# A change to a kernel

A Trainium2 kernel in raw Bass. Each change is traced through the code before it is run; then its result is given, and at the end why.

## The inputs

From the reference program:

~~~python
kernel_name = 'mk_rec_standalone_d1_rec_r8_f56a24'
_drawn_inputs = setup_inputs
def setup_inputs(seed: int=0):
    np.random.seed(seed)
    _w = jnp.asarray
    def _rec_inputs():
        import jax
        import jax.numpy as jnp
        _rk = jax.random.key(seed)
        r_users = jax.random.randint(jax.random.fold_in(_rk, 1), (1024,), 19, 49991, jnp.int32)
        return r_users
    r_users = _rec_inputs()
    def _L0_rec_setup():
        import jax, jax.numpy as jnp
        import numpy as np
        NUM_USERS = 6250
        NUM_ITEMS = 12500
        N_NODES = NUM_USERS + NUM_ITEMS
        NNZ = 250000
        LATENT = 64
        MINI = 16
        N_LAYERS = 3
        BATCH = 1024
        def _propagate(all_emb, rows, cols, vals):
            acc = all_emb
            x = all_emb
            for _ in range(N_LAYERS):
                x = jax.ops.segment_sum(vals[:, None] * x[cols], rows, num_segments=N_NODES)
                acc = acc + x
            return acc / (N_LAYERS + 1)
        def _upsample_nearest(x):
            idx = jnp.arange(LATENT) * MINI // LATENT
            return x[:, idx]
        key = jax.random.key(seed)
        ks = jax.random.split(key, 10)
        return {'emb_user': 0.1 * jax.random.normal(ks[0], (NUM_USERS, LATENT), jnp.float32), 'emb_item': 0.1 * jax.random.normal(ks[1], (NUM_ITEMS, LATENT), jnp.float32), 'bias_user': jnp.zeros((NUM_USERS, 1), jnp.float32), 'bias_item': jnp.zeros((NUM_ITEMS, 1), jnp.float32), 'mm_emb_user': 0.1 * jax.random.normal(ks[2], (NUM_USERS, MINI), jnp.float32), 'mm_emb_item': 0.1 * jax.random.normal(ks[3], (NUM_ITEMS, MINI), jnp.float32), 'graph_vals': jax.random.uniform(ks[4], (NNZ,), jnp.float32) / 32.0, 'users': jax.random.randint(ks[5], (BATCH,), 0, NUM_USERS, jnp.int32), 'graph_rows': jax.random.randint(ks[6], (NNZ,), 0, N_NODES, jnp.int32), 'graph_cols': jax.random.randint(ks[7], (NNZ,), 0, N_NODES, jnp.int32)}
    _L0_rec_all = _L0_rec_setup()
    _L0_rec_in = {k: v for k, v in _L0_rec_all.items() if k in ('emb_user', 'emb_item', 'bias_user', 'bias_item', 'mm_emb_user', 'mm_emb_item', 'graph_vals', 'graph_rows', 'graph_cols')}
    del _L0_rec_all
    return {'r_users': r_users, 'L0_rec_emb_user': _L0_rec_in['emb_user'], 'L0_rec_emb_item': _L0_rec_in['emb_item'], 'L0_rec_bias_user': _L0_rec_in['bias_user'], 'L0_rec_bias_item': _L0_rec_in['bias_item'], 'L0_rec_mm_emb_user': _L0_rec_in['mm_emb_user'], 'L0_rec_mm_emb_item': _L0_rec_in['mm_emb_item'], 'L0_rec_graph_vals': _L0_rec_in['graph_vals'], 'L0_rec_graph_rows': _L0_rec_in['graph_rows'], 'L0_rec_graph_cols': _L0_rec_in['graph_cols']}
def setup_inputs(seed=0):
    import zlib
    import numpy as np
    out = dict(_drawn_inputs(seed))
    spreads = {'L0_rec_bias_user': (0.0, 0.44), 'L0_rec_bias_item': (0.0, 0.1)}
    factors = {'L0_rec_emb_user': 8.0,
     'L0_rec_emb_item': 8.0,
     'L0_rec_mm_emb_user': 8.0,
     'L0_rec_mm_emb_item': 8.0,
     'L0_rec_graph_vals': 8.0}
    for name, (base, spread) in spreads.items():
        noise = np.random.default_rng([zlib.crc32(name.encode()), seed]).standard_normal(out[name].shape)
        drawn = base * np.exp(spread * noise) if base else spread * noise
        out[name] = jnp.asarray(drawn.astype(out[name].dtype))
    for name, factor in factors.items():
        out[name] = (out[name] * factor).astype(out[name].dtype)
    return out
~~~

## The kernel

This version passes the check below. Parts that the changes do not touch are left out, as marked.

~~~python
import itertools
from contextlib import ExitStack
import concourse.bass as bass
from concourse import mybir
FP32 = mybir.dt.float32
BF16 = mybir.dt.bfloat16
I32 = mybir.dt.int32
U16 = mybir.dt.uint16
U8 = mybir.dt.uint8
ALU = mybir.AluOpType
ACT = mybir.ActivationFunctionType
AX = mybir.AxisListType
P = 128
USERS, ITEMS, F, MINI = 6250, 12500, 64, 16
NODES = USERS + ITEMS
NNZ = 250000
BATCH = 1024
LAYERS = 3
TILES = -(-NODES // P)
LOG_N = 18
WIDE = (1 << LOG_N) // P
LOG_WIDE = LOG_N - 7
# ... lines 23 to 29 left out
BLOCK = 4
CHUNK = P * BLOCK
# ... lines 32 to 40 left out
MWIDE = 16 * ROWS_M
# ... lines 42 to 44 left out
CHUNKS = CHUNKS_M - CH0
BODIES = CHUNKS // 16
DUOS = CHUNKS // 2
# ... lines 48 to 63 left out
HROW = ROW // 2
assert POSTS % P == 0 and (POSTS // P) % 4 == 0
HG = 14
PAIRS = HG // 2
# ... lines 68 to 76 stand in the diff
I_TILES = (NODES // P) - UTILES
I_LAST = NODES - (NODES // P) * P
# ... lines 79 to 85 left out
NB = 500
MT = BATCH // P
def build(nc, users, emb_u, emb_i, bias_u, bias_i, mm_u, mm_i, vals, rows, cols, out):
# ... lines 89 to 97 left out
    with ExitStack() as ctx:
        def sb(name, shape, dt):
            return ctx.enter_context(nc.sbuf_tensor(name, shape, dt))
        def sem(name):
            return ctx.enter_context(nc.semaphore(name))
# ... lines 103 to 110 left out
        keys = [store[:, b * MWIDE:(b + 1) * MWIDE] for b in range(2)]
        loads = [store[:, (2 + b) * MWIDE:(3 + b) * MWIDE] for b in range(2)]
# ... lines 113 to 141 left out
        b_raw = ring[:, 0:1024]
        b_keys = ring[:, 1024:2048]
        greater = [ring[:, 5000 + b * 1024:6024 + b * 1024] for b in range(2)]
        bits_m = total[:, 0:MWIDE].bitcast(I32)
        lanes_b = total[:, MWIDE:MWIDE + MWIDE // 2].bitcast(BF16)
# ... lines 147 to 152 stand in the diff
        dflat = dparts[:, :, :, :].rearrange("p s k x -> p (s k x)")
        super_d = sb("super_d", [1, CHUNKS], I32)
        unit_off = ring[0:1, 3000:3000 + P * UCOLS].bitcast(I32)
        slot_off = sb("slot_off", [1, P * UCOLS], I32)
# ... lines 157 to 168 left out
        order_i = ring[:, 8304:8304 + CHUNKS].bitcast(I32)
# ... lines 170 to 175 left out
        high = [ring[:, 2064 + s * 512:2064 + (s + 1) * 512].bitcast(BF16).rearrange("p (u w) -> p u w", w=2 * F) for s in range(2)]
# ... lines 177 to 198 left out
        lane_i = sb("lane_i", [P, 1], I32)
        lane_f = sb("lane_f", [P, 3], FP32)
        late = sb("late", [P, 1], FP32)
        ident = sb("ident", [P, P], FP32)
        earlier = sb("earlier", [P, SUPERS], FP32)
        ones_f = sb("ones_f", [P, P], FP32)
        zeros = sb("zeros", [P, RUNS], FP32)
        nothing = sb("nothing", [P, 512], BF16)
# ... lines 207 to 216 stand in the diff
        unit_word = sb("unit_word", [P, UCOLS], I32)
        who = sb("who", [P, MT], I32)
        who_f = sb("who_f", [P, 4, MT], FP32)
# ... lines 220 to 224 left out
        psum = ctx.enter_context(nc.psum_tensor("psum", [P, 8, 512], FP32))
# ... lines 226 to 230 left out
        masks = [psum[:, 2 * b:2 * b + 2, :].rearrange("p a c -> p (a c)").bitcast(I32) for b in range(2)]
# ... lines 232 to 241 left out
        s_dve = sem("s_dve")
# ... lines 243 to 253 left out
        s_delta = sem("s_delta")
# ... lines 255 to 261 stand in the diff
        s_load = sem("s_load")
        s_ahead = sem("s_ahead")
        s_lturn = sem("s_lturn")
        s_turned = sem("s_turned")
# ... lines 266 to 332 left out
        def piece_of(n):
            return max(k + 1 for k, (a, b) in enumerate(PIECES) for _, t, m in batches[n] if t < b and a < t + m)
# ... lines 335 to 343 stand in the diff
            elif way == 2:
                cuts = ((0, MWIDE, 512 if bit == 9 else 1 << (bit - LOG_WIDE)),)
            else:
                cuts = ((0, MWIDE, 1 << WITHIN[bit]),)
            views = [of[:, a:b].rearrange("p (a w c) -> p a w c", w=2, c=c) for a, b, c in cuts]
            return [v[:, :, 0, :] for v in views], [v[:, :, 1, :] for v in views]
        def group(of, g):
            if g == 2:
                return [of[:, WIDE:MWIDE].rearrange("p (k o s) -> p o k s", o=2, s=HALF)]
            return [of[:, 0:WIDE].rearrange("p (o k s) -> p o k s", o=2, s=P)[:, :, :, g * HALF:(g + 1) * HALF]]
        def by_row(of, p):
            if p == 2 * HALF:
                return of[:, WIDE:MWIDE].rearrange("p (k o s) -> p s o k", o=2, s=HALF)
            s, n = (HALF + P0, HALF - P0) if p == P0 else (0, HALF)
            return of[:, 0:WIDE].rearrange("p (o k s) -> p s o k", o=2, s=P)[:, s:s + n, :, :]
# ... lines 359 to 370 stand in the diff
        KEY_M2 = KEY_HIGH + 6
# ... lines 372 to 375 left out
        LT_M1 = 4 * TURNS + 4
        LT_M2 = LT_M1 + 6
        LT_M3 = LT_M2 + 6
# ... lines 379 to 385 stand in the diff
        AT_LOW = (AT_M2 + len(MSTEPS_LOW)) % 2
        AT_M3 = 1 - AT_LOW
        AHEADS = SORT_STEPS + 1 + len(MSTEPS_HIGH) + len(MSTEPS_LOW)
        block = ctx.enter_context(nc.Block())
        @block.sync
        def _(sp):
# ... lines 392 to 471 left out
        def _(act):
            act.wait_ge(s_blank, 3)
            for a, b in ((0, EVEN_P), (EVEN_P, P - 1)):
                act.dma_start(vals_f[a:b, :], vals[a * T:b * T].rearrange("(p t) -> p t", t=T)).then_inc(s_vals, 16)
# ... lines 476 to 516 stand in the diff
            act.wait_ge(s_novals, 1)
            act.wait_ge(s_lturn, LT_M1)
            ahead_m(SORT_STEPS, AT_M1)
            for n in range(len(MSTEPS_HIGH)):
                ahead_m(SORT_STEPS + 2 + n, (AT_M1 + 1 + n) % 2)
            act.wait_ge(s_load, LOAD_HIGH)
            for b in range(6):
                act.wait_ge(s_turned, TN_M2 + 6 + b + 1)
                nc.scalar.activation(loads[AT_M2][:, b * 512:(b + 1) * 512], psum[:, 6 + b % 2, :], ACT.Copy).then_inc(s_lturn, 1)
            act.wait_ge(s_lturn, LT_M2)
            for n in range(len(MSTEPS_LOW)):
                ahead_m(LOAD_HIGH + n, (AT_M2 + n) % 2)
            act.wait_ge(s_load, LOAD_LOW)
# ... lines 530 to 542 left out
            for layer in range(LAYERS):
# ... lines 544 to 551 left out
                with act.Fori(0, BODIES) as i:
                    for n in range(16):
# ... lines 554 to 558 left out
                        for b in range(BLOCK):
                            of = msg[:, n, b // 2 * HROW + b % 2 * F:b // 2 * HROW + b % 2 * F + F]
# ... lines 561 to 621 left out
        def _(pool):
            pool.iota(iota_i[:, :], pattern=[[1, RUNS]], base=0, channel_multiplier=0).then_inc(s_const, 1)
            pool.iota(lane_i[:, :], pattern=[[1, 1]], base=0, channel_multiplier=1).then_inc(s_const, 1)
# ... lines 625 to 628 left out
            pool.iota(run_i.rearrange("p (r e) -> p r e", e=PAD), pattern=[[1, RUNS - 1], [0, PAD]], base=256,
# ... lines 630 to 656 stand in the diff
            for layer in range(LAYERS):
# ... lines 658 to 661 left out
                with pool.Fori(0, BODIES) as i:
                    for n in range(16):
                        h, c = n // 8, n % 8
                        pool.wait_ge(s_msg, i * 16 + (done + n + 17))
                        pool.sem_inc(s_pace, 1)
# ... lines 667 to 680 left out
        def _(dve):
            chain = [0]
            def link(ins):
                chain[0] += 1
                ins.then_inc(s_dve, 1)
                dve.wait_ge(s_dve, chain[0])
# ... lines 687 to 689 left out
            nc.vector.memset(loads[0][96:P, LAST_E:T], 0.0).then_inc(s_blank, 1)
# ... lines 691 to 698 left out
            dve.sem_inc(s_blank, 1)
            nc.vector.tensor_copy(lane_f[:, 0:1], lane_i[:, :])
# ... lines 701 to 725 stand in the diff
            link(nc.vector.tensor_scalar(bits_b, cols_i, 8, None, ALU.logical_shift_right))
            nc.vector.tensor_copy(row_b, bits_a)
            link(nc.vector.tensor_copy(col_b, bits_b))
            def hot_group(i, s, first):
                if not first:
                    dve.wait_ge(s_hotused, i * 2 + (s - 1))
                of = [b[:, bass.ds(i * (2 * HG) + s * HG, HG)].rearrange("p (g o c) -> p g o c", o=1, c=2) for b in (col_b, row_b)]
# ... lines 733 to 822 left out
            nc.vector.tensor_scalar(unit_word[:, :], unit_tile[:, :], float(TILES - 1), float(F),
                                    ALU.min, ALU.mult).then_inc(s_uword, 1)
# ... lines 825 to 831 left out
            nc.vector.scalar_tensor_tensor(who_i[:, 3, :], who_i[:, 1, :], float(UTILES), who_i[:, 2, :],
                                           ALU.mult, ALU.add).then_inc(s_whoidx, 1)
            dve.wait_ge(s_bias, 16)
            link(nc.vector.tensor_copy(bias_p[:, 0, :], bias_f[:, :]))
# ... lines 836 to 860 stand in the diff
                if n >= 2:
                    dve.wait_ge(s_load, n - 1)
                for a, b, m in zip(low, high, mask):
                    last = nc.vector.tensor_tensor(m, a, b, ALU.is_gt)
                last.then_inc(s_mask, 1)
# ... lines 866 to 871 left out
                last.then_inc(s_key, 1)
            def short_runs(v):
                if len(v.shape) > 3 or v.shape[2] < 512:
                    return v
# ... lines 876 to 951 stand in the diff
            n += 1
            def merge(n, j, way, keyed, at):
                low, high = merged(keys[at], j, way)
                at_m = itertools.accumulate([0] + [v.shape[1] * v.shape[2] for v in low])
# ... lines 956 to 962 stand in the diff
            for b in range(6):
                dve.wait_ge(s_turned, TN_M2 + b + 1)
                nc.vector.tensor_copy(keys[AT_M2][:, b * 512:(b + 1) * 512], psum[:, 6 + b % 2, :]).then_inc(s_key, 1)
# ... lines 966 to 968 left out
            dve.wait_ge(s_key, KEY_LOW)
# ... lines 970 to 984 left out
            for p, e, s in PIECE_P:
                to = slice((p - P0) * 16, (e - P0) * 16)
# ... lines 987 to 989 left out
                to = slice((p - P0) * 4, (e - P0) * 4)
                firsts = slice(0, 8, 4)
                last = nc.vector.tensor_copy(super_f[:, to].rearrange(of_rows, o=2, k=2), by_row(other_i, p)[0:1, :, :, firsts])
            link(last)
            link(nc.vector.tensor_scalar(super_f, super_f, 1.0, 0.0, ALU.subtract, ALU.max))
# ... lines 995 to 1001 stand in the diff
            dve.sem_inc(s_rhot, 1)
            dve.sem_inc(s_found, 2)
            dve.sem_inc(s_sent, 2)
            dve.sem_inc(s_msg, 16)
            dve.sem_inc(s_added, 2)
            dve.sem_inc(s_unit, 2)
            dve.sem_inc(s_add, 2)
            dve.sem_inc(s_digits, 2)
            offs = unit_off[:, :].rearrange("o (i u) -> o i u", u=IU)
            nc.vector.tensor_copy(first_off[:, :].rearrange("o (i u) -> o i u", u=1), offs[:, :, 0:1])
            nc.vector.tensor_tensor(slot_off[:, :].rearrange("o (i u) -> o i u", u=IU), offs,
                                    offs[:, :, 0:1].broadcast_to([1, P * UCOLS // IU, IU]), ALU.subtract).then_inc(s_slots, 1)
# ... lines 1014 to 1029 left out
            for layer in range(LAYERS):
# ... lines 1031 to 1038 left out
                def join(sent, d):
                    dve.wait_ge(s_sent, sent)
                    sums = psum[:, d % 2 * 2:d % 2 * 2 + 2, :].rearrange("p s (a e x f) -> p (s a) e f x", a=2, e=2, x=2)
                    nc.vector.tensor_reduce(msg_sums[:, d, :, :].rearrange("p a (e f) -> p a e f", f=F), sums, AX.X, ALU.add).then_inc(s_added, 1)
# ... lines 1043 to 1056 left out
                def refill(i, h, first):
# ... lines 1058 to 1062 left out
                    if layer == 0:
                        dve.sem_inc(s_dvepace, 1)
                    at = bass.ds(i * 16 + h * 8, 8)
                    nc.vector.tensor_copy(dring[:, h, :], dest_m[:, at])
                    nc.vector.tensor_copy(msg_lanes[:, h * 8:h * 8 + 8, :, :], lanes_m[:, at, :].rearrange("p s (a e) -> p s a e", e=2))
                    nc.vector.tensor_copy(vring[:, h, :].rearrange("p (s e) -> p s e", e=BLOCK), vals_m[:, at, :]).then_inc(s_ringed, 1)
                def send(i, first, final=False):
                    for h in range(2):
# ... lines 1071 to 1084 stand in the diff
                                refill(i, h, first)
                            if layer == 0 and j == 2 and not (final and h == 1):
# ... lines 1087 to 1114 left out
                def add(i, s, at_t):
# ... lines 1116 to 1168 left out
            nc.vector.tensor_copy(u3b[0:F, :], u3[0:F, :]).then_inc(s_u, 1)
        @block.tensor
# ... lines 1171 to 1176 stand in the diff
                    pe.wait_ge(s_hot, i * 2 + (s + 1))
                    by_super = hots[s][:, 0:split].rearrange("p (g v c) -> p g v c", g=PAIRS, c=2)
# ... lines 1179 to 1186 left out
            pe.matmul(ahead_p, earlier[0:SUPERS, :], blocks[:, 0:TILES], start=True, stop=True)
            pe.matmul(per_tile, ones_f[0:SUPERS, :], blocks[:, 0:TILES], start=True, stop=True).then_inc(s_perrow, 1)
# ... lines 1189 to 1220 stand in the diff
                        pe.wait_ge(s_key, key_from + b - 1)
                    else:
                        pe.wait_ge(s_lturn, load_from + b - 2 - keyed + 1)
# ... lines 1224 to 1229 stand in the diff
                room(b, KEY_SORTED, 6, 4 * TURNS)
                if b == 6:
                    pe.wait_ge(s_load, SORT_STEPS)
# ... lines 1233 to 1243 stand in the diff
            for b in range(12):
                room(b, KEY_HIGH, 6, LT_M1)
                if b == 6:
                    pe.wait_ge(s_load, LOAD_HIGH)
# ... lines 1248 to 1250 left out
                last.then_inc(s_turned, 1)
            pe.wait_ge(s_key, KEY_LOW)
            for b in range(12):
                room(b, KEY_LOW, 6, LT_M2)
                if b == 6:
                    pe.wait_ge(s_load, LOAD_LOW)
# ... lines 1257 to 1260 left out
            for layer in range(LAYERS):
# ... lines 1262 to 1281 left out
                def sums(i, final):
                    for n in range(16):
# ... lines 1284 to 1289 left out
                        for b in range(BLOCK):
                            for k in range(2):
                                of = hot[d % 2][:, k, n % 2 * CHUNK + b * P:n % 2 * CHUNK + (b + 1) * P]
# ... lines 1293 to 1312 left out
                with pe.Fori(0, ITERS // 2) as i:
                    for s in range(2):
                        it = layer * ITERS + s
                        _, at_u = nc.values_load_multi_w_load_instructions(
# ... lines 1317 to 1348 left out
            with pe.Fori(0, ITEMS // NB) as j:
                cols_j = bass.ds(j * NB, NB)
                for m in range(MT):
                    pe.wait_ge(s_sig, j * MT + (m + 1))
                    of, rows_m = psum[:, m, 0:NB], slice(m * P, (m + 1) * P)
# ... lines 1354 to 1361 left out
def kernel(**inputs):
# ... lines 1363 to 1368 left out
    for name in _INS:
# ... lines 1370 to 1373 left out
        args.append(nc.dram_tensor(name, a.shape, _mybir.dt.from_np(a.dtype), kind="ExternalInput").ap())
    args.append(nc.dram_tensor("out", (BATCH, ITEMS), _mybir.dt.float32, kind="ExternalOutput").ap())
# ... lines 1376 to 1378 left out
~~~

## The check

Each version is built for the chip and then run in the instruction-level simulator with its race detector on. The run must end, and the outputs must be finite and agree with the reference within bounds. A version can fail by a data race, a semaphore race, a deadlock, NaN or inf, wrong values, a read of memory that it has not written, or a refusal by the build. The simulator fills memory that was never written with NaN and refuses most reads of bytes that still belong to an earlier tile.

## Change 1, to the kernel above

~~~diff
--- before.py
+++ after.py
@@ -68,9 +68,23 @@
 HIST = T // HG
 assert HIST * HG == T and HIST % 2 == 0
 VALUES = TILES + 1
-PASSES = [(k, [j for j in range(k - 1, -1, -1) if j >= 9] if k > LOG_WIDE else [],
-           [j for j in range(k - 1, -1, -1) if j < 9 or k <= LOG_WIDE]) for k in range(1, LOG_N + 1)]
-WITHIN = {7: 0, 8: 1, 2: 2, 3: 3, 4: 4, 5: 5, 6: 6, 0: 7, 1: 8, 9: 9, 10: 10}
+PASSES = [(k, [j for j in range(k - 1, -1, -1) if j >= 7] if k > LOG_WIDE else [],
+           [j for j in range(k - 1, -1, -1) if j < 7 or k <= LOG_WIDE]) for k in range(1, LOG_N + 1)]
+PLACE_ONE = {9: 0, 10: 1, 0: 2, 1: 3, 2: 4, 3: 5, 4: 6, 5: 7, 6: 8, 7: 9, 8: 10}
+PLACE_TWO = {16: 0, 17: 1, 11: 2, 12: 3, 13: 4, 14: 5, 15: 6, 9: 7, 10: 8, 7: 9, 8: 10}
+STEPS, TURN = [], {}
+for pass_k, second_way, first_way in PASSES:
+    if second_way:
+        TURN[len(STEPS)] = "out"
+        STEPS += [(pass_k, j, 2) for j in second_way]
+        TURN[len(STEPS)] = "in"
+    STEPS += [(pass_k, j, 1) for j in first_way]
+SORT_STEPS = len(STEPS)
+TURNED = [sum(t <= n for t in TURN) for n in range(SORT_STEPS + 1)]
+AT = [(n + TURNED[n]) % 2 for n in range(SORT_STEPS + 1)]
+OWN_MASK = [t + 1 for t in TURN]
+SUBS = [n - sum(m < n for m in OWN_MASK) for n in range(SORT_STEPS + 1)]
+WITHIN = {2: 0, 3: 1, 4: 2, 5: 3, 6: 4, 7: 5, 8: 6, 0: 7, 1: 8}
 UTILES = -(-USERS // P)
 U_LANES = USERS - (UTILES - 1) * P
 I_FIRST = UTILES * P - USERS
@@ -147,6 +161,8 @@
         bits_r = total[:, 2 * MWIDE:2 * MWIDE + MWIDE // BLOCK].bitcast(I32).rearrange("p (c l) -> p c l", l=P)
         runs_b = total[:, 4608:4608 + MWIDE // BLOCK // 2].bitcast(BF16)
         vals_m = sb("vals_m", [P, CHUNKS, BLOCK], FP32)
+        signs = vals_m[:, 0:7 * P // BLOCK, :].rearrange("p c b -> p (c b)")
+        diagonals = vals_m[:, 7 * P // BLOCK:14 * P // BLOCK, :].rearrange("p c b -> p (c b)")
         lanes_m = sb("lanes_m", [P, CHUNKS, BLOCK], BF16)
         dest_m = sb("dest_m", [P, CHUNKS], I32)
         dparts = sb("dparts", [P, SUPERS, 2, PARTS], BF16)
@@ -207,10 +223,9 @@
         wide_lane = sb("wide_lane", [P, P, 8], BF16)
         turn_i = sb("turn_i", [P, 8], I32)
         gray_i = sb("gray_i", [P, 1], I32)
+        place_i = sb("place_i", [P, 2], I32)
         turn = sb("turn", [P, 8], FP32)
         back = sb("back", [P, 2], FP32)
-        rank_i = sb("rank_i", [P, 2], I32)
-        rank_f = sb("rank_f", [P, 2], FP32)
         edges = sb("edges", [P, 4], FP32)
         unit_no = sb("unit_no", [P, UCOLS], I32)
         unit_tile = sb("unit_tile", [P, UCOLS], FP32)
@@ -255,7 +270,10 @@
         s_dturn = sem("s_dturn")
         s_dparts = sem("s_dparts")
         s_key = sem("s_key")
-        s_flip = sem("s_flip")
+        s_diagonals = sem("s_diagonals")
+        s_signs = sem("s_signs")
+        s_signed = sem("s_signed")
+        s_ownmask = sem("s_ownmask")
         s_mask = sem("s_mask")
         s_flipped = sem("s_flipped")
         s_greater = sem("s_greater")
@@ -335,9 +353,17 @@
         def width(n):
             return sum(k for _, _, k in batches[n]) * P
         def pair(of, bit, way):
-            at = WITHIN[bit] if way == 1 or bit < LOG_WIDE else bit - LOG_WIDE
+            at = (PLACE_ONE if way == 1 else PLACE_TWO)[bit]
             v = of[:, 0:WIDE].rearrange("p (a w c) -> p a w c", w=2, c=1 << at)
             return [v[:, :, 0, :]], [v[:, :, 1, :]]
+        def bank_of(of, b):
+            return of[:, b * 512:(b + 1) * 512].rearrange("p (i q) -> p i q", q=4)
+        def bank_turned(b, way):
+            if way == "out":
+                return psum[:, 4 + b, :].rearrange("p (i q) -> p i q", q=4)
+            return psum[:, 4 + b, :].rearrange("p (q i) -> p i q", q=4)
+        def bank_natural(bank):
+            return bank.rearrange("p (q m z) -> p q z m", q=4, z=4)
         def merged(of, bit, way):
             if way == 2 and bit == 10:
                 cuts = ((0, WIDE, WIDE // 2), (WIDE, MWIDE, HALF))
@@ -359,12 +385,6 @@
         MSTEPS_HIGH = [16, 15, 14, 13, 12, 11, 10, 9]
         MSTEPS_LOW = [8, 7, 6, 5, 4, 3, 2, 1, 0]
         TURNS = 2 * (LOG_N - LOG_WIDE)
-        SORT_STEPS = sum(len(a) + len(b) for _, a, b in PASSES)
-        STRETCHES = [(sum(len(b) for k, a, b in PASSES if not a), True)]
-        for k, second_way, first_way in PASSES:
-            if second_way:
-                STRETCHES += [(len(second_way), True), (len(first_way), k < LOG_N)]
-        assert sum(n for n, _ in STRETCHES) == SORT_STEPS
         KEY_SORTED = SORT_STEPS + 4 * TURNS
         KEY_M1 = KEY_SORTED + 6
         KEY_HIGH = KEY_M1 + 2 + len(MSTEPS_HIGH)
@@ -379,7 +399,8 @@
         TN_M1 = 8 * TURNS
         TN_M2 = TN_M1 + 10
         TN_M3 = TN_M2 + 12
-        AT_SORTED = (SORT_STEPS + TURNS) % 2
+        AT_SORTED = AT[SORT_STEPS]
+        MASKS_SORTED = SUBS[SORT_STEPS]
         AT_M1 = 1 - AT_SORTED
         AT_HIGH = (AT_M1 + 1 + len(MSTEPS_HIGH)) % 2
         AT_M2 = 1 - AT_HIGH
@@ -476,41 +497,43 @@
             act.dma_start(vals_f[P - 1:P, 0:LAST_E], vals[(P - 1) * T:NNZ].rearrange("(p t) -> p t", p=1)).then_inc(s_vals, 16)
             act.dma_start(bias_f[:, :], bias_i.rearrange("(p n) -> p n", p=125)).then_inc(s_bias, 16)
             act.dma_start(who[:, :], users.rearrange("(p m) -> p m", m=MT)).then_inc(s_who, 16)
-            steps = turns = at = 0
-            def ahead():
-                if steps:
-                    act.wait_ge(s_load, steps)
+            def ahead(n):
+                if n:
+                    act.wait_ge(s_load, n)
                 else:
                     act.wait_ge(s_vals, 48)
                     act.wait_ge(s_blank, 4)
-                if turns:
-                    act.wait_ge(s_lturn, 4 * turns)
-                nc.scalar.activation(loads[1 - at][:, 0:WIDE], loads[at][:, 0:WIDE], ACT.Copy).then_inc(s_ahead, 1)
+                if TURNED[n]:
+                    act.wait_ge(s_lturn, 4 * TURNED[n])
+                nc.scalar.activation(loads[1 - AT[n]][:, 0:WIDE], loads[AT[n]][:, 0:WIDE], ACT.Copy).then_inc(s_ahead, 1)
             def mask_of(n):
-                act.wait_ge(s_greater, n + 1)
+                act.wait_ge(s_greater, SUBS[n] + 1)
                 if n >= 2:
                     act.wait_ge(s_load, n - 1)
-                nc.scalar.activation(masks[n % 2].bitcast(FP32), greater[n % 2], ACT.Relu).then_inc(s_mask, 1)
-            def bring():
-                act.wait_ge(s_load, steps)
+                nc.scalar.activation(masks[n % 2].bitcast(FP32), greater[SUBS[n] % 2], ACT.Relu).then_inc(s_mask, 1)
+            def bring_keys(n):
+                for b in range(2):
+                    act.wait_ge(s_turned, 8 * (TURNED[n] - 1) + b + 1)
+                    nc.scalar.activation(bank_of(keys[AT[n]], b), bank_turned(b, TURN[n]), ACT.Copy).then_inc(s_key, 1)
+            def bring_loads(n):
+                act.wait_ge(s_load, n)
                 for b in range(4):
-                    act.wait_ge(s_turned, 8 * turns + 4 + b + 1)
-                    nc.scalar.activation(loads[1 - at][:, b * 512:(b + 1) * 512], psum[:, 4 + b, :],
-                                         ACT.Copy).then_inc(s_lturn, 1)
-            for count, turn_after in STRETCHES:
-                mask_of(steps)
-                for n in range(count):
-                    ahead()
-                    steps, at = steps + 1, 1 - at
-                    if n + 1 < count:
-                        mask_of(steps)
-                if turn_after:
-                    bring()
-                    turns, at = turns + 1, 1 - at
+                    act.wait_ge(s_turned, 8 * (TURNED[n] - 1) + 4 + b + 1)
+                    nc.scalar.activation(bank_of(loads[AT[n]], b), bank_turned(b, TURN[n]), ACT.Copy).then_inc(s_lturn, 1)
+            mask_of(0)
+            for n in range(SORT_STEPS):
+                if n in TURN:
+                    bring_loads(n)
+                if TURN.get(n + 1) == "in":
+                    bring_keys(n + 1)
+                ahead(n)
+                if n + 1 < SORT_STEPS and n + 1 not in OWN_MASK:
+                    mask_of(n + 1)
             act.wait_ge(s_load, SORT_STEPS)
             for b in range(4):
                 act.wait_ge(s_turned, TN_M1 + 6 + b + 1)
-                nc.scalar.activation(loads[AT_M1][:, b * 512:(b + 1) * 512], psum[:, 6 + b % 2, :], ACT.Copy).then_inc(s_lturn, 1)
+                nc.scalar.activation(loads[AT_M1][:, b * 512:(b + 1) * 512].rearrange("p (q z m) -> p q z m", q=4, z=4),
+                                     bank_natural(psum[:, 6 + b % 2, :]), ACT.Copy).then_inc(s_lturn, 1)
             def ahead_m(n, at):
                 act.wait_ge(s_load, n)
                 nc.scalar.activation(loads[1 - at], loads[at], ACT.Copy).then_inc(s_ahead, 1)
@@ -630,27 +653,20 @@
                       channel_multiplier=256).then_inc(s_const, 1)
             pool.memset(edge_f, SENTINEL).then_inc(s_const, 1)
             pool.memset(blank, 0.0).then_inc(s_const, 1)
-            steps = turns = at = 0
-            def greater_of(j, way):
-                low, high = pair(keys[at], j, way)
-                if steps:
-                    pool.wait_ge(s_key, steps + 4 * turns)
-                if steps >= 2:
-                    pool.wait_ge(s_mask, steps - 1)
-                nc.gpsimd.tensor_tensor(greater[steps % 2].rearrange("p (a c) -> p a c", c=low[0].shape[2]), low[0], high[0],
+            def greater_of(n):
+                k, j, way = STEPS[n]
+                low, high = pair(keys[AT[n]], j, way)
+                if n:
+                    pool.wait_ge(s_key, n + 4 * TURNED[n])
+                if j == k - 1 and k <= LOG_WIDE:
+                    pool.wait_ge(s_flipped, k)
+                if SUBS[n] >= 2:
+                    pool.wait_ge(s_mask, SUBS[n] - 1)
+                nc.gpsimd.tensor_tensor(greater[SUBS[n] % 2].rearrange("p (a c) -> p a c", c=low[0].shape[2]), low[0], high[0],
                                         ALU.subtract).then_inc(s_greater, 1)
-            for k, second_way, first_way in PASSES:
-                if second_way:
-                    turns, at = turns + 1, 1 - at
-                    for j in second_way:
-                        greater_of(j, 2)
-                        steps, at = steps + 1, 1 - at
-                    turns, at = turns + 1, 1 - at
-                else:
-                    pool.wait_ge(s_flipped, k)
-                for j in first_way:
-                    greater_of(j, 1)
-                    steps, at = steps + 1, 1 - at
+            for n in range(SORT_STEPS):
+                if n not in OWN_MASK:
+                    greater_of(n)
             pool.wait_ge(s_bkeys, 1)
             pool.iota(order_i, pattern=[[P, CHUNKS]], base=(CH0 - SKIP) * P, channel_multiplier=0).then_inc(s_orders, 1)
             pool.wait_ge(s_zeroed, 64)
@@ -701,25 +717,28 @@
             nc.vector.tensor_copy(iota_r[:, :], iota_i[:, :])
             nc.vector.tensor_copy(iota_l[:, :], iota_i[:, 0:P])
             nc.vector.tensor_copy(value_no[:, :, :], iota_i[:, 0:VALUES].rearrange("p (v o) -> p v o", o=1).broadcast_to([P, VALUES, 2]))
-            nc.vector.tensor_scalar(gray_i[:, :], lane_i[:, :], 1, None, ALU.logical_shift_right)
-            nc.vector.tensor_scalar(rank_i[:, 0:1], lane_i[:, :], 2, None, ALU.logical_shift_right)
-            link(nc.vector.tensor_scalar(rank_i[:, 1:2], lane_i[:, :], 3, 5, ALU.bitwise_and, ALU.logical_shift_left))
+            nc.vector.tensor_scalar(place_i[:, 0:1], lane_i[:, :], 2, None, ALU.logical_shift_right)
+            link(nc.vector.tensor_scalar(place_i[:, 1:2], lane_i[:, :], 3, 5, ALU.bitwise_and, ALU.logical_shift_left))
+            link(nc.vector.tensor_tensor(place_i[:, 0:1], place_i[:, 0:1], place_i[:, 1:2], ALU.bitwise_or))
+            nc.vector.tensor_scalar(gray_i[:, :], place_i[:, 0:1], 1, None, ALU.logical_shift_right)
             nc.vector.tensor_scalar(ident[:, :], iota_l[:, :], lane_f[:, 0:1], None, ALU.is_equal)
             nc.vector.tensor_scalar(earlier[:, :], iota_l[:, 0:SUPERS], lane_f[:, 0:1], None, ALU.is_gt).then_inc(s_ready, 1)
             nc.vector.tensor_copy(wide_lane[:, :, :], iota_l[:, :].rearrange("p (l o) -> p l o", o=1).broadcast_to([P, P, 8]))
             nc.vector.tensor_scalar(lane_f[:, 1:2], lane_f[:, 0:1], float(P), None, ALU.add)
             nc.vector.tensor_scalar(late[:, :], lane_f[:, 0:1], float(SUPERS - 1), NEVER, ALU.is_equal, ALU.mult)
             nc.vector.tensor_scalar(edges[:, 0:1], lane_f[:, 0:1], 256.0, 256.0 + RUNS - 1, ALU.mult, ALU.add)
-            nc.vector.tensor_copy(rank_f[:, :], rank_i[:, :])
-            link(nc.vector.tensor_tensor(gray_i[:, :], gray_i[:, :], lane_i[:, :], ALU.bitwise_xor))
+            link(nc.vector.tensor_tensor(gray_i[:, :], gray_i[:, :], place_i[:, 0:1], ALU.bitwise_xor))
             for b in range(6):
                 nc.vector.tensor_scalar(turn_i[:, b:b + 1], gray_i[:, :], b, 1, ALU.logical_shift_right, ALU.bitwise_and)
-            nc.vector.tensor_scalar(turn_i[:, 6:7], lane_i[:, :], 6, 1, ALU.logical_shift_right, ALU.bitwise_and)
-            link(nc.vector.tensor_scalar(turn_i[:, 7:8], lane_i[:, :], 1, None, ALU.bitwise_and))
-            nc.vector.tensor_tensor(rank_f[:, 0:1], rank_f[:, 0:1], rank_f[:, 1:2], ALU.add)
+            nc.vector.tensor_scalar(turn_i[:, 6:7], place_i[:, 0:1], 6, 1, ALU.logical_shift_right, ALU.bitwise_and)
+            link(nc.vector.tensor_scalar(turn_i[:, 7:8], place_i[:, 0:1], 1, None, ALU.bitwise_and))
             link(nc.vector.tensor_scalar(turn[:, :], turn_i[:, :], -2.0, 1.0, ALU.mult, ALU.add))
             nc.vector.tensor_scalar(back[:, 0:1], turn[:, 7:8], -1.0, None, ALU.mult)
-            nc.vector.tensor_scalar(back[:, 1:2], turn[:, 6:7], -1.0, None, ALU.mult)
+            link(nc.vector.tensor_scalar(back[:, 1:2], turn[:, 6:7], -1.0, None, ALU.mult))
+            for b in range(7):
+                of = turn[:, b:b + 1] if b < 6 else back[:, 1:2]
+                last = nc.vector.tensor_scalar(diagonals[:, b * P:(b + 1) * P], ident[:, :], of, None, ALU.mult)
+            last.then_inc(s_diagonals, 1)
             dve.wait_ge(s_rows, 48)
             dve.wait_ge(s_cols, 48)
             nc.vector.tensor_scalar(bits_a, rows_i, 7, None, ALU.logical_shift_right)
@@ -836,25 +855,28 @@
             link(nc.vector.tensor_tensor(bias_r[:, :], bias_f[:, :], bias_p[:, 0, :], ALU.subtract))
             link(nc.vector.tensor_copy(bias_p[:, 1, :], bias_r[:, :]))
             nc.vector.tensor_tensor(bias_p[:, 2, :], bias_r[:, :], bias_p[:, 1, :], ALU.subtract).then_inc(s_biasp, 1)
-            steps = turns = at = 0
-            def flips(k):
-                of = keys[at][:, 0:WIDE]
+            dve.wait_ge(s_signs, 1)
+            for b in range(2):
+                last = nc.vector.tensor_copy(signs[:, b * 512:min((b + 1) * 512, 7 * P)], psum[:, 6 + b, 0:min(512, 7 * P - b * 512)])
+            last.then_inc(s_signed, 1)
+            dve.wait_ge(s_signed, 1)
+            def flips(k, n):
+                of = keys[AT[n]][:, 0:WIDE]
+                if n:
+                    dve.wait_ge(s_key, n + 4 * TURNED[n])
                 if k == 1:
                     v = pair(of, 1, 1)[1][0]
-                    link(nc.vector.tensor_scalar(v, v, -1.0, None, ALU.mult))
-                elif k <= LOG_WIDE - 1:
-                    s, t = sorted((WITHIN[k - 1], WITHIN[k]))
+                    last = nc.vector.tensor_scalar(v, v, -1.0, None, ALU.mult)
+                elif k < LOG_WIDE:
+                    s, t = sorted((PLACE_ONE[k - 1], PLACE_ONE[k]))
                     v = of.rearrange("p (a w b v c) -> p a w b v c", w=2, v=2, c=1 << s, b=1 << (t - s - 1))
                     nc.vector.tensor_scalar(v[:, :, 0, :, 1, :], v[:, :, 0, :, 1, :], -1.0, None, ALU.mult)
-                    link(nc.vector.tensor_scalar(v[:, :, 1, :, 0, :], v[:, :, 1, :, 0, :], -1.0, None, ALU.mult))
-                elif k == LOG_WIDE:
-                    one, two = of[:, 0:WIDE // 2], of[:, WIDE // 2:WIDE]
+                    last = nc.vector.tensor_scalar(v[:, :, 1, :, 0, :], v[:, :, 1, :, 0, :], -1.0, None, ALU.mult)
+                else:
+                    one, two = (v[0] for v in pair(of, LOG_WIDE - 1, 1))
                     nc.vector.tensor_scalar(one, one, turn[:, 7:8], None, ALU.mult)
-                    link(nc.vector.tensor_scalar(two, two, back[:, 0:1], None, ALU.mult))
-                elif k < LOG_N:
-                    nc.vector.tensor_scalar(of, of, turn[:, k - LOG_WIDE - 1:k - LOG_WIDE], None, ALU.mult).then_inc(s_flip, 1)
-                else:
-                    nc.vector.tensor_scalar(of, of, back[:, 1:2], None, ALU.mult).then_inc(s_flip, 1)
+                    last = nc.vector.tensor_scalar(two, two, back[:, 0:1], None, ALU.mult)
+                last.then_inc(s_flipped, 1)
             def compare(n, keyed, low, high, low_to, high_to, mask, inplace=False):
                 if n:
                     dve.wait_ge(s_key, keyed)
@@ -876,76 +898,84 @@
                 if v.shape[1] > 1:
                     return v.rearrange("p a (x c) -> p x a c", c=256)
                 return v.rearrange("p a (y x c) -> p x (a y) c", y=2, c=256)
-            def follow(n, aheads, low_v, high_v, low_vto, high_vto, mask):
-                dve.wait_ge(s_mask, n + 1)
+            def follow(aheads, low_v, high_v, low_vto, high_vto, mask):
                 dve.wait_ge(s_ahead, aheads)
                 for v, to, m in zip(high_v, low_vto, mask):
                     nc.vector.copy_predicated(short_runs(to), short_runs(m), short_runs(v))
                 for v, to, m in zip(low_v, high_vto, mask):
                     last = nc.vector.copy_predicated(short_runs(to), short_runs(m), short_runs(v))
                 last.then_inc(s_load, 1)
-            def order_keys(n, keyed, low, high, low_to, high_to):
+            def mask_at(n):
+                return masks[n % 2].rearrange("p (a c) -> p a c", c=pair(keys[0], *STEPS[n][1:])[0][0].shape[2])
+            def order_keys(n):
+                k, j, way = STEPS[n]
+                low, high = pair(keys[AT[n]], j, way)
+                low_to, high_to = pair(keys[1 - AT[n]], j, way)
                 if n:
-                    dve.wait_ge(s_key, keyed)
-                    dve.wait_ge(s_greater, n)
+                    dve.wait_ge(s_key, n + 4 * TURNED[n])
+                    dve.wait_ge(s_greater, SUBS[n])
+                if j == k - 1 and k <= LOG_WIDE:
+                    dve.wait_ge(s_flipped, k)
+                if n in OWN_MASK:
+                    nc.vector.tensor_tensor(mask_at(n), low[0], high[0], ALU.is_gt).then_inc(s_ownmask, 1)
                 nc.vector.tensor_tensor(low_to[0], low[0], high[0], ALU.min)
                 nc.vector.tensor_tensor(high_to[0], low[0], high[0], ALU.max).then_inc(s_key, 1)
-            late_step = []
-            def carry():
-                for n, j, way, frm in late_step:
-                    low, high = pair(loads[frm], j, way)
-                    mask = [masks[n % 2].rearrange("p (a c) -> p a c", c=low[0].shape[2])]
-                    follow(n, n + 1, low, high, *pair(loads[1 - frm], j, way), mask)
-                late_step.clear()
-            def step(j, way):
-                order_keys(steps, steps + 4 * turns, *pair(keys[at], j, way), *pair(keys[1 - at], j, way))
-                carry()
-                late_step.append((steps, j, way, at))
-            def bring():
-                for b in range(4):
-                    dve.wait_ge(s_turned, 8 * turns + b + 1)
-                    nc.vector.tensor_copy(keys[1 - at][:, b * 512:(b + 1) * 512], psum[:, 4 + b, :]).then_inc(s_key, 1)
+            def move_values(n):
+                k, j, way = STEPS[n]
+                if n in OWN_MASK:
+                    dve.wait_ge(s_ownmask, OWN_MASK.index(n) + 1)
+                else:
+                    dve.wait_ge(s_mask, SUBS[n] + 1)
+                follow(n + 1, *pair(loads[AT[n]], j, way), *pair(loads[1 - AT[n]], j, way), [mask_at(n)])
+            def bring(n):
+                dve.wait_ge(s_greater, SUBS[n])
+                for b in range(4) if TURN[n] == "out" else range(2, 4):
+                    dve.wait_ge(s_turned, 8 * (TURNED[n] - 1) + b + 1)
+                    to = keys[AT[n]][:, b * 512:(b + 1) * 512]
+                    if TURN[n] == "out":
+                        t = STEPS[n][0] - LOG_WIDE - 1
+                        by_q = "p (q i) -> p q i"
+                        nc.vector.tensor_tensor(to.rearrange(by_q, q=4), psum[:, 4 + b, :].rearrange(by_q, q=4),
+                                                signs[:, t * P:(t + 1) * P].rearrange("p (o i) -> p o i", o=1).broadcast_to([P, 4, P]),
+                                                ALU.mult).then_inc(s_key, 1)
+                    else:
+                        nc.vector.tensor_copy(bank_of(keys[AT[n]], b), bank_turned(b, "in")).then_inc(s_key, 1)
             dve.wait_ge(s_vals, 48)
-            for k, second_way, first_way in PASSES:
-                if steps:
-                    dve.wait_ge(s_key, steps + 4 * turns)
-                flips(k)
-                if second_way:
-                    carry()
-                    bring()
-                    turns, at = turns + 1, 1 - at
-                    for j in second_way:
-                        step(j, 2)
-                        steps, at = steps + 1, 1 - at
-                    carry()
-                    bring()
-                    turns, at = turns + 1, 1 - at
-                else:
-                    dve.sem_inc(s_flipped, 1)
-                for j in first_way:
-                    step(j, 1)
-                    steps, at = steps + 1, 1 - at
-            carry()
+            flips(1, 0)
+            for n in range(SORT_STEPS):
+                k, j, way = STEPS[n]
+                if n in TURN:
+                    bring(n)
+                    move_values(n - 1)
+                order_keys(n)
+                if j == 0 and k < LOG_WIDE:
+                    flips(k + 1, n + 1)
+                if n and n not in TURN:
+                    move_values(n - 1)
+            move_values(SORT_STEPS - 1)
             dve.wait_ge(s_bload, 32)
             for q in range(2):
-                last = nc.vector.tensor_copy(b_keys[:, q * 512:(q + 1) * 512].rearrange("p (b l h) -> p b l h", b=BLOCK, h=4),
-                                             b_raw[:, q * 512:(q + 1) * 512].rearrange("p (h l b) -> p b l h", h=4, b=BLOCK))
+                last = nc.vector.tensor_copy(b_keys[:, q * 512:(q + 1) * 512].rearrange("p (b l) -> p b l", b=BLOCK),
+                                             b_raw[:, q * 512:(q + 1) * 512].rearrange("p (l b) -> p b l", b=BLOCK))
             last.then_inc(s_bkeys, 1)
             dve.wait_ge(s_load, SORT_STEPS)
             nc.vector.memset(loads[AT_M1][:, WIDE:MWIDE], 0.0).then_inc(s_novals, 1)
             for b in range(6):
                 dve.wait_ge(s_turned, TN_M1 + b + 1)
                 of, to = psum[:, 6 + b % 2, :], keys[AT_M1][:, b * 512:(b + 1) * 512]
+                if b < 4:
+                    of, to = bank_natural(of), to.rearrange("p (q z m) -> p q z m", q=4, z=4)
                 nc.vector.tensor_scalar(to, of, -1.0 / (1 << LIFT) if b < 4 else 1.0, None, ALU.mult).then_inc(s_key, 1)
             a, b = AT_M1, 1 - AT_M1
             n = SORT_STEPS
             mask = [mmasks[n % 2][:, 0:16 * HALF].rearrange("p (o k s) -> p o k s", o=2, s=HALF)]
             compare(n, KEY_M1, group(keys[a], 1), group(keys[a], 2), group(keys[b], 1), group(keys[b], 2), mask)
-            follow(n, n + 1, group(loads[a], 1), group(loads[a], 2), group(loads[b], 1), group(loads[b], 2), mask)
+            dve.wait_ge(s_mask, n - SORT_STEPS + MASKS_SORTED + 1)
+            follow(n + 1, group(loads[a], 1), group(loads[a], 2), group(loads[b], 1), group(loads[b], 2), mask)
             n += 1
             mask = [mmasks[n % 2][:, 0:16 * HALF].rearrange("p (o k s) -> p o k s", o=2, s=HALF)]
             compare(n, KEY_M1 + 1, group(keys[a], 0), group(keys[b], 2), group(keys[b], 0), group(keys[b], 2), mask, True)
-            dve.wait_ge(s_mask, n + 1)
+            dve.wait_ge(s_mask, n - SORT_STEPS + MASKS_SORTED + 1)
             dve.wait_ge(s_load, n)
             link(nc.vector.copy_predicated(group(loads[b], 0)[0], mask[0], group(loads[b], 2)[0]))
             nc.vector.copy_predicated(group(loads[b], 2)[0], mask[0], group(loads[a], 0)[0]).then_inc(s_load, 1)
@@ -956,7 +986,8 @@
                 mask = [mmasks[n % 2][:, a:a + v.shape[1] * v.shape[2]].rearrange("p (a c) -> p a c", c=v.shape[2])
                         for a, v in zip(at_m, low)]
                 compare(n, keyed, low, high, *merged(keys[1 - at], j, way), mask)
-                follow(n, n, *merged(loads[at], j, way), *merged(loads[1 - at], j, way), mask)
+                dve.wait_ge(s_mask, n - SORT_STEPS + MASKS_SORTED + 1)
+                follow(n, *merged(loads[at], j, way), *merged(loads[1 - at], j, way), mask)
             for q, j in enumerate(MSTEPS_HIGH):
                 merge(n, j, 2, KEY_M1 + 2 + q, (AT_M1 + 1 + q) % 2)
                 n += 1
@@ -995,7 +1026,7 @@
             link(nc.vector.tensor_scalar(super_f, super_f, float(SUPERS - 1), None, ALU.min))
             link(nc.vector.tensor_scalar(super_d[:, :], super_f, float(2 * PARTS), None, ALU.mult))
             dve.wait_ge(s_orders, 1)
-            nc.vector.tensor_scalar(dest_m[:, :], order_i, rank_f[:, 0:1], None, ALU.add)
+            nc.vector.tensor_scalar(dest_m[:, :], order_i, lane_f[:, 0:1], None, ALU.add)
             nc.vector.memset(xparts[:, TILES, :, :], 0.0).then_inc(s_decoded, 1)
             dve.wait_ge(s_uoff, 16)
             dve.sem_inc(s_hots, 4)
@@ -1071,14 +1102,14 @@
                         for j in range(4):
                             d = h * 4 + j
                             dve.wait_ge(s_sent, i * 8 + (layer * DUOS + d + 1))
+                            if not (first and d < 2):
+                                join(i * 8 + (layer * DUOS + d + 1), (d + 6) % 8)
                             if j % 2 == 0:
                                 dve.wait_ge(s_idx[j // 2], i * 32 + (layer * BODIES * 2 + h + 1) * 16)
                             for k in range(2):
                                 last = nc.vector.tensor_scalar(hot[d % 2][:, k, :], idx[j // 2][:, j % 2 * 2 * CHUNK:(j % 2 + 1) * 2 * CHUNK],
                                                                lane_f[:, k:k + 1], None, ALU.is_equal)
                             last.then_inc(s_hots, 1)
-                            if not (first and d < 2):
-                                join(i * 8 + (layer * DUOS + d + 1), (d + 6) % 8)
                             if j == 1:
                                 if layer == 0:
                                     place(i, h)
@@ -1171,6 +1202,9 @@
         def _(pe):
             pe.wait_ge(s_ready, 1)
             pe.matmul(joint, ones_f[:, 0:SUPERS], zeros[:, 0:TILES], start=True, stop=True, skip_group_check=True)
+            pe.wait_ge(s_diagonals, 1)
+            pe.matmul(psum[:, 6, :], ones_f[:, :], diagonals[:, 0:4 * P], start=True, stop=True)
+            pe.matmul(psum[:, 7, 0:3 * P], ones_f[:, :], diagonals[:, 4 * P:7 * P], start=True, stop=True).then_inc(s_signs, 1)
             split = SUPERS * HG
             with pe.Fori(0, HIST // 2) as i:
                 for s in range(2):
@@ -1189,32 +1223,27 @@
             pe.wait_ge(s_delta, 1)
             pe.transpose(dturn[0], delta[:, 0:P], ident[0:SUPERS, 0:SUPERS])
             pe.transpose(dturn[1], delta[:, P:RUNS], ident[0:SUPERS, 0:SUPERS]).then_inc(s_dturn, 1)
-            steps = turns = at = 0
-            def carry():
-                pe.wait_ge(s_key, steps + 4 * turns)
-                for b in range(8):
-                    of = (keys if b < 4 else loads)[at]
-                    if b == 4:
-                        pe.wait_ge(s_load, steps)
-                        if turns:
-                            pe.wait_ge(s_lturn, 4 * turns)
-                    if b >= 4:
-                        pe.wait_ge(s_key, steps + 4 * turns + b - 4 + 1)
+            def carry(n):
+                turns, of = TURNED[n] - 1, 1 - AT[n]
+                def columns_of(side, b, q):
+                    if TURN[n] == "out":
+                        return side[:, b * 512:(b + 1) * 512].rearrange("p (i q) -> p q i", q=4)[:, q, :]
+                    return side[:, (4 * b + q) * P:(4 * b + q + 1) * P]
+                pe.wait_ge(s_key, n + 4 * turns)
+                if turns:
+                    pe.wait_ge(s_lturn, 4 * turns)
+                for b in range(4):
                     for q in range(4):
-                        last = pe.transpose(psum[:, 4 + b % 4, q * P:(q + 1) * P],
-                                            of[:, (b * 4 + q) % 16 * P:((b * 4 + q) % 16 + 1) * P], ident[:, :])
+                        last = pe.transpose(psum[:, 4 + b, q * P:(q + 1) * P], columns_of(keys[of], b, q), ident[:, :])
                     last.then_inc(s_turned, 1)
-            for k, second_way, first_way in PASSES:
-                if second_way:
-                    pe.wait_ge(s_flip, k - LOG_WIDE)
-                    carry()
-                    turns, at = turns + 1, 1 - at
-                    for j in second_way:
-                        steps, at = steps + 1, 1 - at
-                    carry()
-                    turns, at = turns + 1, 1 - at
-                for j in first_way:
-                    steps, at = steps + 1, 1 - at
+                pe.wait_ge(s_load, n)
+                pe.wait_ge(s_key, n + 4 * turns + 4)
+                for b in range(4):
+                    for q in range(4):
+                        last = pe.transpose(psum[:, 4 + b, q * P:(q + 1) * P], columns_of(loads[of], b, q), ident[:, :])
+                    last.then_inc(s_turned, 1)
+            for n in TURN:
+                carry(n)
             def room(b, key_from, keyed, load_from):
                 if b >= 2:
                     if b - 2 < keyed:
@@ -1224,6 +1253,8 @@
             def flat_turn(of, b, q):
                 n = 4 * b + q
                 return of[:, n * P:(n + 1) * P]
+            def sorted_turn(of, b, q):
+                return of[:, 0:WIDE].rearrange("p (l r) -> p r l", r=16)[:, b + 4 * q, :]
             pe.wait_ge(s_key, KEY_SORTED)
             pe.wait_ge(s_bkeys, 1)
             for b in range(10):
@@ -1233,11 +1264,11 @@
                     pe.wait_ge(s_lturn, 4 * TURNS)
                 for q in range(4):
                     if b < 4:
-                        of = flat_turn(keys[AT_SORTED], b, q)
+                        of = sorted_turn(keys[AT_SORTED], b, q)
                     elif b < 6:
                         of = flat_turn(b_keys, b - 4, q)
                     else:
-                        of = flat_turn(loads[AT_SORTED], b - 6, q)
+                        of = sorted_turn(loads[AT_SORTED], b - 6, q)
                     last = pe.transpose(psum[:, 6 + b % 2, q * P:(q + 1) * P], of, ident[:, :])
                 last.then_inc(s_turned, 1)
             pe.wait_ge(s_key, KEY_HIGH)
~~~

### Trace

1. Hunks in order.
 - Constants: `PASSES` now cuts at bit 7. New: `PLACE_ONE`, `PLACE_TWO`, `STEPS`, `TURN`, `TURNED`, `AT`, `OWN_MASK`, `SUBS`.
 - `signs` and `diagonals` are views of `vals_m`.
 - `place_i` is added; `rank_i` and `rank_f` go.
 - `s_flip` goes; `s_diagonals`, `s_signs`, `s_signed`, `s_ownmask` come.
 - `pair` is changed; helpers `bank_of`, `bank_turned`, `bank_natural` are new.
 - `STRETCHES` goes; `AT_SORTED` and `MASKS_SORTED` come from tables.
 - ScalarE: `ahead(n)`, `mask_of(n)`, `bring_keys`, `bring_loads`.
 - GpSimd: `greater_of(n)` skips `OWN_MASK`.
 - VectorE: lane setup, diagonals, signs copy, `flips`, `order_keys`, `move_values`, `bring`, `b_keys` order, merge waits, `dest_m`, and `join` moved ahead of the hot writes.
 - TensorE: two sign matmuls into banks 6 and 7, `carry(n)`, `sorted_turn`.

2. Do the `vals_m` views fit? They need 14*128/4 = 448 chunks. 250000 nonzeros in chunks of 512 need at least 489 chunks. The views fit. `diagonals` is written in full by seven ops of 128 columns, and the last one increments `s_diagonals`, which TensorE awaits before reading.

3. Are the signs right? `ones_f` times a diagonal puts turn[i] in column i on every partition. Bank 6 takes 512 columns and bank 7 takes 384, each within 2 KiB. VectorE copies 512 and then min(1024,896)-512 = 384, after `s_signs`. For pass k, t = k-12, so k=18 selects b=6, which is `back[:, 1:2]`. Each sign therefore belongs to an old partition, which is the column i after the turn. Which banks hold `joint`, `ahead_p`, `per_tile` and `dturn` is in left-out lines and is not guessed at.

4. Layout one: column bits 0,1 hold element bits 9,10; column bits 2..8 hold 0..6; column bits 9,10 hold 7,8. "out": `columns_of` picks column b*512 + 4*i + q, so psum[i, 4+b, q*128 + old partition]. The DVE writes the same flat order. Column bits 0..6 are then the old partition, 7,8 are q (bits 9,10), and 9,10 are b (bits 7,8). `PLACE_TWO` has 9:7, 10:8, 7:9, 8:10, and 16:0, 17:1, 11:2. This agrees with `place_i` = (lane>>2) | ((lane&3)<<5).

5. ScalarE on an "out" turn uses `bank_of(...)`, of shape [128,128,4], and `bank_turned(b,"out")`, also [128,128,4]. Both flatten identically, so the load copy matches the key copy.

6. "in": TensorE takes contiguous column groups (4b+q)*128, so psum[i, 4+b, q*128 + j], with j the new column index. Layout one needs the value at column b*512 + 4*j + q. The destination `bank_of` is `"p (i q) -> p i q"` with q=4: shape [128,128,4], steps 4 and 1. The source must be read as [128,128,4] with steps 1 and 128. The text is `rearrange("p (q i) -> p q i", q=4)`: shape [128,4,128], steps 128 and 1. Is there a later permutation? The callers pass it directly, as in `nc.scalar.activation(bank_of(...), bank_turned(b, TURN[n]), ACT.Copy)` and `nc.vector.tensor_copy(bank_of(keys[AT[n]], b), bank_turned(b, "in"))`. There is none. Output [128,128,4] meets input [128,4,128].

7. What follows from that? There are 512 elements per partition on both sides, but the dimensions differ. If the builder compares operand shapes, it refuses at the first "in" turn. If it only streams, the copy is a flat identity: column b*512 + q*128 + j gets the element where layout one expects 4*j + q. `pair(..., 1)` then compares the wrong bits from pass 12 on and the sort order breaks. The Trainium skill does not say whether the builder compares shapes. The surrounding code reshapes even for a singleton: `first_off[:, :].rearrange("o (i u) -> o i u", u=1)` is matched to `offs[:, :, 0:1]`, and `greater[...]` is reshaped to the pair's view. That would fit a shape check at these calls, but does not show one.

8. Handshakes around turns. First turn: passes 1..11 give 66 steps, so `TURN[66]="out"`; five steps (11..7) follow, then `TURN[71]="in"`. At 71, `carry(71)` waits `s_key` >= 71+4 = 75 and `s_lturn` >= 4. ScalarE `bring_keys(71)` waits `s_turned` 9 and 10, and VectorE takes b=2,3 at 11 and 12; together they make four increments. Load transposes wait 71+4+4 = 79, meaning all key banks were read. `bring_keys(71)` overwrites `keys[AT[70]]`; was GpSimd's read of it done? Step 70 is not in `OWN_MASK` (67, 72, ...), and `mask_of(70)` earlier on ScalarE waited for `s_greater` of that step. Ordered.

9. Own mask, n=67: VectorE writes `masks[1]`. The previous reader, `move_values(65)`, is complete: `order_keys(67)` waits for `s_key` to count `order_keys(66)`, which VectorE issues after `move_values(65)`. `move_values(67)` waits `s_ownmask` 1. The mask write is 4-byte int32 to PSUM, with two SBUF inputs, which is legal.

10. Greater slots: `SUBS` counts only GpSimd steps. The wait `s_mask` >= SUBS-1 protects slot SUBS%2. The merge waits add `MASKS_SORTED` in place of n+1, consistent with the skipped increments.

11. Final turn: `sorted_turn` takes columns 16*l + b + 4*q, so b is bits 9,10, q is bits 0,1, and l is bits 2..8. `bank_natural` reads old partition (m z) as z m, putting 16,17 above 11..15. Both sides have shape [128,4,4,32], unlike step 6.

12. `join` before `s_hots`: it waits for `s_sent`, already met by the preceding wait at the same value, so no cycle is seen in printed lines. `dest_m` with `lane_f[:, 0:1]` has a written operand.

13. Weighing: the only fault found is the "in" view of `bank_turned`. It is certain on every schedule, and is met while instructions are created, at the first inward turn. The forecast is a refusal over mismatched operand shapes; should the builder accept equal element counts, wrong values would follow instead. No race or deadlock was found in the printed lines.

Verdict before the run: the build refuses it (chance of passing: 5 in 100).

### Result

The version failed with a data race.

~~~text
RaceCondition: Single-core race (core 0)
READ(gray_i) without proper synchronization with prior op WRITE(gray_i) which is DVE instruction #19, but this READ is only synchronized with DVE instructions through #18.
Prior Instruction I-3287 : DVE TensorScalarPtr wait:S[s_dve]>=3 out=[dt.int32@gray_i_set:[[1, 128], [1, 1]]] in=[dt.int32@place_i_set:[[2, 128], [1, 1]], 1] op0=AluOpType.logical_shift_right reverse0=False op1=AluOpType.bypass reverse1=False apply_transpose=False is_tensor_scalar_addr=False is_scalar_tensor_tensor=False is_tensor_tensor_scan=False negate_second_output=False 
Current Instruction I-3294 : DVE TensorTensor out=[dt.int32@gray_i_set:[[1, 128], [1, 1]]] in=[dt.int32@gray_i_set:[[1, 128], [1, 1]], dt.int32@place_i_set:[[2, 128], [1, 1]]] op=AluOpType.bitwise_xor  update:S[s_dve]++1
~~~

## Trying a fix

Both instructions in the message are VectorE's. The prior one, I-3287, DVE #19, shifts `place_i` into `gray_i` after `s_dve` >= 3; the current one, I-3294, XORs `gray_i` and is synchronized only through #18. The last wait before both is the `link` on the `place_i` OR. The shift comes after it, and no op between shift and XOR is linked, so queue order alone does not show the write complete. Before the change, the `link` on `rank_i` followed the shift and covered it. Change 1 made the shift read `place_i`, moved it below that wait and gave it no wait of its own.

A repair must supply a completion wait or an explicit drain before the XOR. Linking the shift is the narrowest place. The other printed setup chains, `place_i`, `turn_i`, `turn` and `back`, are linked before their reads.

~~~diff
--- before.py
+++ after.py
@@ -721,5 +721,5 @@
             link(nc.vector.tensor_scalar(place_i[:, 1:2], lane_i[:, :], 3, 5, ALU.bitwise_and, ALU.logical_shift_left))
             link(nc.vector.tensor_tensor(place_i[:, 0:1], place_i[:, 0:1], place_i[:, 1:2], ALU.bitwise_or))
-            nc.vector.tensor_scalar(gray_i[:, :], place_i[:, 0:1], 1, None, ALU.logical_shift_right)
+            link(nc.vector.tensor_scalar(gray_i[:, :], place_i[:, 0:1], 1, None, ALU.logical_shift_right))
             nc.vector.tensor_scalar(ident[:, :], iota_l[:, :], lane_f[:, 0:1], None, ALU.is_equal)
             nc.vector.tensor_scalar(earlier[:, :], iota_l[:, 0:SUPERS], lane_f[:, 0:1], None, ALU.is_gt).then_inc(s_ready, 1)
~~~

The linked shift increments `s_dve`, VectorE waits for that count, and only then can the XOR read `gray_i`; `chain` renumbers the later waits itself, and no space is added. The race stopped the run early, so later faults may still show: the own masks reuse a PSUM slot without a wait on `s_load`, and left-out lines may use the banks of the sign matmuls. Passing is still likelier than not. Chance of passing: 72 in 100.

The patched version passed the check.

The run confirms that the linked shift removes the race, and no other fault showed in the simulator; the patched version was not run on a chip. The patch cures the fault with a real wait and keeps the whole change. It also holds back the six operations after the shift, none of which reads `gray_i`. A `link` on the `edges` line, just before the XOR, would cover the shift by the same rule (not run). The bank clash feared in the forecast was a guess at left-out lines. The mask slot named there needs no wait on `s_load`: before an own mask at step n, `order_keys(n)` waits for `s_key` to count `order_keys(n - 1)`, which VectorE issues after `move_values(n - 2)`, the last reader of that slot.

## Why change 1 failed

The deciding rule: a VectorE instruction that reads what an earlier one wrote needs a wait on that write's completion, or an explicit drain, between the two. `link` gives such a wait for its own instruction and for the VectorE instructions before it. The Trainium skill's page "VectorE: DVE Perf Modes" states the rule too: the DRAIN does not make a same-engine read-after-write safe. Before the change, the bare shift was protected by the link behind it.

On a chip (not run), harm is unlikely: that page measured that one intervening VectorE op removes the stale read, and here there are six. So this looks like the checker's objection only, though the page offers a measurement there and no guarantee.

The trace in hindsight. No step visited the cause. Step 1 listed "lane setup" and step 4 used only the arithmetic of `place_i`. The neighbours of the moved shift were never walked.

Step 6 was false. It quoted the inward view as `"p (q i) -> p q i"`, but the code returns `psum[:, 4 + b, :].rearrange("p (q i) -> p i q", q=4)`. That is [128,128,4] with steps 1 and 128, exactly what step 6 said was required, and equal in shape to `bank_of`. The string it quoted resembles `by_q` in `bring`, used there on both sides of the outward turn. Steps 7 and 13 built a refusal, and wrong values as fallback, on that misquotation. Step 11's contrast with step 6 falls too. The patched version keeps `bank_turned` unchanged and passed, so the fault that step 6 named does not exist.

To carry over. When a producer is moved past a completion wait that covered it, find the next wait that covers its completion and check that the reader's engine meets it before the first reader. Copy the deciding expression from the code before drawing a shape fault from it.
